# A change to a kernel

A Trainium2 kernel in Tile. Each change is traced through the code before it is run; then its result is given, and at the end why.

## The inputs

From the reference program:

~~~python
kernel_name = 'mk_conv_preact_d2_conv_nchw768_32eb48'
~~~

The reference program's inputs, by name, type and shape:

~~~text
x: float32 [2, 768, 64, 64]
L0_conv_in_proj_w: float32 [1536, 768]
L0_conv_conv_w: float32 [1536, 1, 3, 3]
L0_conv_conv_b: float32 [1536]
L0_conv_x_proj_w: float32 [56, 1536]
L0_conv_dt_w: float32 [1, 1536, 48]
L0_conv_dt_b: float32 [1, 1536]
L0_conv_A_log: float32 [1, 1536, 4]
L0_conv_D_param: float32 [1, 1536]
L0_conv_ln_g: float32 [1536]
L0_conv_ln_b: float32 [1536]
L0_conv_out_proj_w: float32 [768, 1536]
L1_conv_W_qkv: float32 [768, 768]
L1_conv_W_out: float32 [768, 768]
L1_conv_temp: float32 [12, 1]
~~~

## The kernel

This version passes the check below. Parts that the changes do not touch are left out, as marked.

~~~python
from contextlib import ExitStack
import concourse.bass as bass
import concourse.tile as tile
from concourse import mybir
from concourse._compat import with_exitstack
F32 = mybir.dt.float32
AF = mybir.ActivationFunctionType
ALU = mybir.AluOpType
AX = mybir.AxisListType
PSUM = bass.MemoryType.PSUM
DRAM = bass.MemoryType.DRAM
P = 128
NB, DM, H, W = 2, 768, 64, 64
L = H * W
DI = 2 * DM
R = DM // 16
NS = 4
RX = R + 2 * NS
KM = DM // P
KI = DI // P
G = 32
GC = DM // G
HEADS = 12
HD = DM // HEADS
EPS = 1e-5
TR = 8
TL = TR * W
NT = H // TR
NI = NB * NT
NQ0 = NI * KI
QL = 512
NQ = L // QL
NB4 = QL // P
PC_W, PC_A, PC_D, PC_CB, PC_DB, PC_G, PC_B, PC_N = 0, 9, 13, 14, 15, 16, 17, 18
EXPLN_SET = "natural_log_exp_and_others"
SILU_SET = "silu_and_others"
SOFTPLUS_SET = "softplus"
DMA_TAPS = ((0, 2, 6), (0, 2, 6), (0, 2, 6), (0, 2))
PE_TAPS = ((), (), (1,), (1, 7))
FILL_TAPS = (1,)
AHEAD = 15
BEHIND = 12
N_SLOT = AHEAD + BEHIND + 9 + 9 + 1
N_WEIGHT = 4
N_MORE = 29
N_TAIL = BEHIND + 3 + AHEAD + 2
XD2 = 64
XM = XD2 + R
# ... lines 49 to 52 left out
):
    ident, ones, eps_c = consts
    wp = ctx.enter_context(tc.tile_pool(name="l0w", bufs=1))
    right = ExitStack()
    r0 = right.enter_context(tc.tile_pool(name="l0r", bufs=1, side="right"))
    pc = wp.tile([P, KI, PC_N], F32, name="pc")
    nc.sync.dma_start(pc, pc_in)
    comb = wp.tile([P, 2, P], F32, name="comb")
    nc.sync.dma_start(comb, comb_in)
    xsum = r0.tile([P, XM], F32, name="xsum")
    nc.sync.dma_start(xsum, xsum_in)
    pick = wp.tile([2, P + 1], F32, name="pick")
    nc.sync.dma_start(pick, pick_in)
    xp_w = r0.tile([P, KI, XD2], F32, name="xp_w")
    dt_w = r0.tile([XM, KI // 2, P], F32, name="dt_w")
    neg_a = r0.tile([P, KI, NS], F32, name="neg_a")
    bias_o = wp.tile([P, KM], F32, name="bias_o")
    xscale = [wp.tile([P, KM], F32, name=f"xscale{b}") for b in range(NB)]
    xbias = [wp.tile([P, KM], F32, name=f"xbias{b}") for b in range(NB)]
    xv = [x[b].rearrange("(k p) h w -> p k (h w)", p=P) for b in range(NB)]
    gp = ctx.enter_context(tc.tile_pool(name="l0gn", bufs=1))
    st_in = [gp.tile([P, KM, L // 512, 6], F32, name="st_in")] * NB
    mv_in = [gp.tile([P, KM, 2], F32, name=f"mv_in{b}") for b in range(NB)]
    xs_bufs = [r0.tile([P, TR + 2, W + 2], F32, name=f"xs{j}") for j in range(2)]
    carry = [r0.tile([P, 2, W], F32, name=f"carry{c}") for c in range(KI)]
    state = [r0.tile([P, NS], F32, name=f"state{c}") for c in range(KI)]
    zeros = r0.tile([P, W + 2], F32, name="zeros")
# ... lines 80 to 84 left out
    xd = r0.tile([XM, TL], F32, name="xd")
    rs = wp.tile([P, TL], F32, name="rs")
    slots = [wp.tile([P, TL], F32, name=f"u{j}") for j in range(N_SLOT)]
    def take():
        return slots.pop(0)
    give = slots.append
    wst = [wp.tile([P, KM * P], F32, name=f"w{j}") for j in range(N_WEIGHT)]
    def take_w(chunks):
        return wst.pop(0).rearrange("p (k m) -> p k m", k=chunks)
    def give_w(w):
        wst.append(w.rearrange("p k m -> p (k m)"))
    wk = ctx.enter_context(tc.tile_pool(name="l0wk", bufs=2))
    psA = ctx.enter_context(tc.tile_pool(name="l0_psa", bufs=1, space=PSUM))
    psC = ctx.enter_context(tc.tile_pool(name="l0_psc", bufs=1, space=PSUM))
    psZ = ctx.enter_context(tc.tile_pool(name="l0_psz", bufs=1, space=PSUM))
    psX = ctx.enter_context(tc.tile_pool(name="l0_psx", bufs=1, space=PSUM))
    psO = ctx.enter_context(tc.tile_pool(name="l0_pso", bufs=1, space=PSUM))
    psS = ctx.enter_context(tc.tile_pool(name="l0_pss", bufs=1, space=PSUM))
    acc = psC.tile([P, 512], F32, tag="acc", name="acc_mark")
    nc.tensor.matmul(acc, ident, xs_bufs[0][:, :TR, :W], start=True, stop=True)
    pieces = {}
    def gn_load(b, v):
        k, h = divmod(v, L // 512)
        if b == 0:
            pieces[b, v] = take()
        else:
            tag, bufs = (("delta", 3), ("sq", 3), ("du", 2))[v % 8 // 3]
            pieces[b, v] = wk.tile([P, 512], F32, tag=tag, name=f"xg{b}_{v}", bufs=bufs)
        nc.sync.dma_start(pieces[b, v], xv[b][:, k, h * 512 : (h + 1) * 512])
    def gn_piece(b, v):
        k, h = divmod(v, L // 512)
        piece = pieces.pop((b, v))
        nc.vector.bn_stats(st_in[b][:, k, h, :], piece)
        if b == 0:
            give(piece)
    def gn_parts(name, mv, mean, rstd, then):
        st = {"held": []}
        def load(what):
            if what in st:
                return
            if what == "avg":
                st["held"] = [take()]
                st["avg"] = st["held"][0][:, : KM * G].rearrange("p (k g) -> p k g", g=G)
                nc.sync.dma_start(st["avg"], gavg_in)
            else:
                st["held"] = [take(), take()]
                st["sel"] = []
                for h, t in enumerate(st["held"]):
                    t = t[:G, : KM // 2 * P].rearrange("g (k p) -> g k p", p=P)
                    nc.sync.dma_start(t, gsel_in[:, h * (KM // 2) : (h + 1) * (KM // 2), :])
                    st["sel"] += [t[:, k, :] for k in range(KM // 2)]
        def done(what):
            st.pop(what)
            for t in st["held"]:
                give(t)
        def average(src):
            st["ps"] = psZ.tile([P, 512], F32, tag="pz", name=f"pg_{name}")
            for k in range(KM):
                nc.tensor.matmul(st["ps"][:G, 0:1], st["avg"][:, k, :], src[:, k : k + 1], start=(k == 0), stop=(k == KM - 1))
            done("avg")
        def groups():
            st["gs"] = gp.tile([G, 1], F32, tag="gn_g", name=f"gs_{name}")
            nc.vector.tensor_copy(st["gs"], st["ps"][:G, 0:1])
        def spread_groups():
            st["ps"] = psZ.tile([P, 512], F32, tag="pz", name=f"pb_{name}")
            for k in range(KM):
                nc.tensor.matmul(st["ps"][:, k : k + 1], st["sel"][k], st["gs"], start=True, stop=True)
            done("sel")
        d = gp.tile([P, KM], F32, tag="gn_d", name=f"d_{name}")
        def deviations():
            nc.vector.tensor_copy(mean, st["ps"][:, :KM])
            nc.vector.tensor_sub(d, mv[:, :, 0], mean)
            nc.vector.tensor_mul(d, d, d)
            nc.vector.tensor_add(d, d, mv[:, :, 1])
        def variance():
            nc.vector.tensor_scalar_add(d, st["ps"][:, :KM], EPS)
            nc.scalar.activation(d, d, AF.Sqrt)
        def end():
            nc.vector.reciprocal(rstd, d)
            then()
        nothing = lambda: None
        return [
            (lambda: load("avg"), lambda: average(mv[:, :, 0]), groups),
            (lambda: load("sel"), spread_groups, deviations),
            (lambda: load("avg"), lambda: average(d), groups),
            (lambda: load("sel"), spread_groups, variance),
            (nothing, nothing, end),
        ]
    def gn_finish(b):
        for k in range(KM):
            nc.vector.bn_aggr(mv_in[b][:, k, :], st_in[b][:, k, :, :])
        mean = gp.tile([P, KM], F32, name=f"xmean{b}")
        def then():
            nc.vector.tensor_mul(xbias[b], mean, xscale[b])
            nc.vector.tensor_scalar_mul(xbias[b], xbias[b], -1.0)
            nc.vector.tensor_scalar_mul(stats1[b][:, :, 2 * NT], mv_in[b][:, :, 0], -1.0)
        return gn_parts(f"x{b}", mv_in[b], mean, xscale[b], then)
    HM = DM // 2
    def out_weights_load(sp):
        wg = sp.tile([P, KI, DM], F32, name="wg")
        for k in range(0, KI, 3):
            nc.sync.dma_start(wg[:, k : k + 3, :], out_wT[k * P : (k + 3) * P, :].rearrange("(k p) m -> p k m", p=P))
        return wg
    def out_weights(sp, wg):
        gb = psO.tile([P, 2, 512], F32, tag="po", name="pgb")
        for e in range(2):
            for k in range(KI):
                nc.tensor.matmul(
                    gb[:2, e, :HM], pc[:, k, PC_G : PC_B + 1], wg[:, k, e * HM : (e + 1) * HM], start=(k == 0), stop=(k == KI - 1)
                )
        rows = sp.tile([2, 2, HM], F32, name="gb_rows")
        nc.scalar.copy(rows, gb[:2, :, :HM])
        rv = rows.rearrange("r e m -> r (e m)")
        pb = psS.tile([P, 512], F32, tag="st", name="pbo")
        for m in range(KM):
            nc.tensor.matmul(pb[:, m : m + 1], rv[:, m * P : (m + 1) * P], pick[:, P : P + 1], start=True, stop=True)
        nc.scalar.copy(bias_o, pb[:, :KM])
        wm = psO.tile([P, 2, 512], F32, tag="po", name="pwm")
        for e in range(2):
            nc.tensor.matmul(wm[:, e, :HM], pick[:, :P], rows[:, e, :], start=True, stop=True)
        wmean = sp.tile([P, 2, HM], F32, name="wmean")
        nc.scalar.copy(wmean, wm[:, :, :HM])
        for k in range(KI):
            nc.gpsimd.tensor_scalar_mul(wg[:, k, :], wg[:, k, :], pc[:, k, PC_G : PC_G + 1])
            nc.gpsimd.tensor_sub(wg[:, k, :], wg[:, k, :], wmean.rearrange("p e m -> p (e m)"))
    def out_weights_store(wg, k):
        nc.sync.dma_start(
            wo_dr[:, k // 3, :, k % 3, :].rearrange("q p m -> p q m"), wg[:, k, :].rearrange("p (q m) -> p q m", m=2 * P)
        )
    us, deltas, dus, sqs, tms = {}, {}, {}, {}, {}
    xts, x0s, wis, wos, pas, accs, dgs, pxs, pzs, sts, pos, xrs = {}, {}, {}, {}, {}, {}, {}, {}, {}, {}, {}, {}
    def where(n):
        i, c = divmod(n, KI)
        return i, c, i // NT, i % NT
    def load_x(i, k):
        b, t = divmod(i, NT)
        xt = take()
        n = min(TL, L - W - t * TL)
        nc.sync.dma_start(xt[:, :n], xv[b][:, k, W + t * TL : W + t * TL + n])
        if n < TL and b + 1 < NB:
            nc.sync.dma_start(xt[:, n:], xv[b + 1][:, k, : TL - n])
        xts[i, k] = xt
    def norm_x(i, k):
        b, t = divmod(i, NT)
        n = min(TL, L - W - t * TL)
        for bb, c in ((b, slice(0, n)), (b + 1, slice(n, TL))):
            if bb < NB and c.start < TL:
                nc.scalar.activation(
                    xts[i, k][:, c], xts[i, k][:, c], AF.Identity, bias=xbias[bb][:, k : k + 1], scale=xscale[bb][:, k : k + 1]
                )
    def load_wi(n):
        w = take_w(KM)
        nc.sync.dma_start(w, in_wP[n % KI])
        wis[n] = w
    def load_wo(g):
        r = g % KI
        w = take_w(3)
        nc.sync.dma_start(w, wo_dr[r // 4, r % 4])
        wos[g] = w
    def row0(n):
        if n == 0:
            x0s["tile"] = take()
            x0s[0] = x0s["tile"][:, : KM * W].rearrange("p (k w) -> p k w", w=W)
            nc.sync.dma_start(x0s[0], xv[0][:, :, :W])
            for k in range(KM):
                nc.scalar.activation(
                    x0s[0][:, k, :], x0s[0][:, k, :], AF.Identity, bias=xbias[0][:, k : k + 1], scale=xscale[0][:, k : k + 1]
                )
        p0 = psZ.tile([P, 512], F32, tag="pz", name=f"pa0_{n}")
        for k in range(KM):
            nc.tensor.matmul(p0[:, :W], wis[n][:, k, :], x0s[0][:, k, :], start=(k == 0), stop=(k == KM - 1))
        nc.scalar.copy(carry[n][:, 1, :], p0[:, :W])
        if n == KI - 1:
            give(x0s.pop("tile"))
    def in_proj(n):
        i, c, b, t = where(n)
        nn = TL if t < NT - 1 or b + 1 < NB else TL - W
        w = wis.pop(n)
        pa = psA.tile([P, 512], F32, tag="psa", name=f"pa{n}")
        for k in range(KM):
            nc.tensor.matmul(pa[:, :nn], w[:, k, :], xts[i, k][:, :nn], start=(k == 0), stop=(k == KM - 1))
        pas[n] = pa
        give_w(w)
        if c == KI - 1:
            for k in range(KM):
                give(xts.pop((i, k)))
    def in_proj_evict(n):
# ... lines 272 to 279 left out
        else:
            nc.scalar.copy(xs[:, TR + 1, :], zeros)
            if b + 1 < NB:
                nc.scalar.copy(carry[c][:, 0, :], zeros[:, :W])
                nc.scalar.copy(carry[c][:, 1, :], pa[:, (TR - 1) * W :])
    def dma_taps(a):
        return DMA_TAPS[a % 4] if a >= AHEAD else ()
    def pe_taps(a):
        return PE_TAPS[a % 4] if a >= AHEAD else FILL_TAPS
    def diag(a):
        c = a % KI
        dg = wk.tile([P, 2, P], F32, tag="dg", name=f"dg{a}")
        for q, j in enumerate(pe_taps(a)):
            nc.scalar.activation(dg[:, q, :], ident, AF.Copy, scale=pc[:, c, PC_W + j : PC_W + j + 1])
        dgs[a] = dg
    def tap_act(a):
        acc = psC.tile([P, 512], F32, tag="acc", name=f"acc{a}")
        nc.scalar.activation(
            acc.rearrange("p (h w) -> p h w", w=W), xs_bufs[a % 2][:, 1 : 1 + TR, 1 : 1 + W], AF.Copy,
            scale=pc[:, a % KI, PC_W + 4 : PC_W + 5],
        )
        accs[a] = acc
    def taps_act(a):
        xs, c = xs_bufs[a % 2], a % KI
        tms[a] = (tm_bufs[a % 2], tm_bufs[2], tm_bufs[3 + a % 2])
        for tm, j in zip(tms[a], dma_taps(a)):
            dy, dx = divmod(j, 3)
            nc.scalar.activation(
                tm.rearrange("p (h w) -> p h w", w=W), xs[:, dy : dy + TR, dx : dx + W], AF.Copy,
                scale=pc[:, c, PC_W + j : PC_W + j + 1],
            )
    def taps_dma_sum(a, q):
        nc.gpsimd.dma_start(tms[a][0], tms[a][q], accum_op=ALU.add)
    def taps_dma(a):
        nc.gpsimd.dma_start(us[a], tms.pop(a)[0], accum_op=ALU.add)
    def taps_pe(a):
        xs, dg = xs_bufs[a % 2], dgs.pop(a)
        for q, j in enumerate(pe_taps(a)):
            dy, dx = divmod(j, 3)
            nc.tensor.matmul(
                accs[a], dg[:, q, :], xs[:, dy : dy + TR, dx : dx + W], start=False, stop=(j == pe_taps(a)[-1]),
                skip_group_check=True,
            )
    def taps_dve(a):
        c = a % KI
        taps = [j for j in range(9) if j != 4 and j not in pe_taps(a) + dma_taps(a)]
        xs, acc = xs_bufs[a % 2], accs.pop(a).rearrange("p (h w) -> p h w", w=W)
        u = take()
        us[a] = u
        for j in taps:
            dy, dx = divmod(j, 3)
            dst = u.rearrange("p (h w) -> p h w", w=W) if j == taps[-1] else acc
            nc.vector.scalar_tensor_tensor(
                dst, xs[:, dy : dy + TR, dx : dx + W], pc[:, c, PC_W + j : PC_W + j + 1], acc, ALU.mult, ALU.add
            )
    def silu(a):
        nc.scalar.activation(us[a], us[a], AF.Silu, bias=pc[:, a % KI, PC_CB : PC_CB + 1])
    def x_proj_pair(a):
        i, c, b, t = where(a)
        if c == 0:
            pxs[i] = psX.tile([P, 512], F32, tag="px", name=f"px{i}")
        for e in range(2):
            nc.tensor.matmul(
                pxs[i][e * XD2 : (e + 1) * XD2, :], xp_w[:, c + e, :], us[a + e], start=(c == 0), stop=(c == KI - 2)
            )
    def x_halves(i):
        xe = take()
        nc.scalar.copy(xe, pxs.pop(i))
        pxs["halves"] = xe
    def x_sum(i):
        px = psX.tile([P, 512], F32, tag="px", name=f"pxs{i}")
        nc.tensor.matmul(px[:XM, :], xsum, pxs["halves"], start=True, stop=True)
        give(pxs.pop("halves"))
        pxs["sum"] = px
    def x_dbl(i):
        nc.scalar.copy(xd, pxs.pop("sum")[:XM, :])
        nc.sync.dma_start(bc_dr[i], xd[R : R + 2 * NS, :])
    def load_bc(i, h):
        nc.sync.dma_start(bc[:, h * NS : (h + 1) * NS, :], bc_dr[i][h * NS : (h + 1) * NS, :].partition_broadcast(P))
    def dt_pair(g):
        pz = psZ.tile([P, 2, 512], F32, tag="pz", name=f"pz{g}")
        for e in range(2):
            r = slice(e * XD2, e * XD2 + R)
            nc.tensor.matmul(pz[:, e, :], dt_w[r, (g % KI) // 2, :], xd[r, :], start=True, stop=True)
        pzs[g] = pz
    def softplus_pair(g):
        pz = pzs.pop(g)
        for e in range(2):
            deltas[g + e] = wk.tile([P, TL], F32, tag="delta", name=f"dl{g + e}", bufs=3)
            nc.scalar.activation(deltas[g + e], pz[:, e, :], AF.Softplus, bias=pc[:, (g + e) % KI, PC_DB : PC_DB + 1])
    def exps(g):
        c = g % KI
        for n in range(NS):
            nc.scalar.activation(das[g % 2][:, n, 1:], deltas[g], AF.Exp, scale=neg_a[:, c, n : n + 1])
    def du(g):
        dus[g] = wk.tile([P, TL], F32, tag="du", name=f"du{g}")
        nc.gpsimd.tensor_mul(dus[g], deltas.pop(g), us[g])
    def ysums(g, n):
        return ysum[:, n * (1 + g % 2), :]
    def sum1(g):
        da = das[g % 2]
        nc.gpsimd.tensor_add(ysum[:, 0 : 2 + g % 2 : 1 + g % 2, :], da[:, 0:2, 1:], da[:, 2:4, 1:])
    def d_times_u(g):
        nc.scalar.activation(us[g], us[g], AF.Copy, scale=pc[:, g % KI, PC_D : PC_D + 1])
    def y_dma(g, n):
        nc.gpsimd.dma_start(us[g], ysums(g, n), accum_op=ALU.add)
    def scan(g):
        i, c, b, t = where(g)
        nc.vector.tensor_mul(s[:, :, 1:], dus.pop(g).unsqueeze(1).to_broadcast([P, NS, TL]), bc[:, :NS, :])
        sf = s.rearrange("p n l -> p (n l)")
        nc.vector.tensor_tensor_scan(sf, das[g % 2].rearrange("p n l -> p (n l)"), sf, 0.0, ALU.mult, ALU.add)
    def state_in(g):
        i, c, b, t = where(g)
        nc.scalar.copy(s[:, :, 0], state[c] if t else zeros[:, :NS])
    def times_c(g):
        nc.vector.tensor_mul(das[g % 2][:, :, 1:], s[:, :, 1:], bc[:, NS:, :])
    def state_out(g):
        i, c, b, t = where(g)
        if t < NT - 1:
            nc.scalar.copy(state[c], s[:, :, TL])
    def square(g):
        sqs[g] = wk.tile([P, TL], F32, tag="sq", name=f"sq{g}", bufs=3)
        nc.scalar.activation(sqs[g], us[g], AF.Square)
    def sums_pair(g):
        i, c, b, t = where(g)
        if c == 0:
            sts[i] = psS.tile([P, 512], F32, tag="st", name=f"st{i}")
        st = sts[i]
        for j in range(4):
            e = j % 2
            src = us[g + e] if j < 2 else sqs.pop(g + e)
            nc.tensor.matmul(st[32 * j : 32 * (j + 1), :], ones[:, :32], src, start=(c == 0), stop=(c == KI - 2))
    def norm_sums(i):
        pt = wk.tile([P, TL], F32, tag="sq", name=f"pt{i}", bufs=3)
        nc.scalar.copy(pt, sts.pop(i))
        sqs["pt"] = pt
    def norm_rs(i):
        pt = sqs.pop("pt")
        pm = psZ.tile([P, 2, 512], F32, tag="pz", name=f"pm{i}")
        for e in range(2):
            nc.tensor.matmul(pm[:, e, :], comb[:, e, :], pt, start=True, stop=True)
        mu2 = wk.tile([P, TL], F32, tag="sq", name=f"mu2_{i}", bufs=3)
        nc.scalar.activation(mu2, pm[:, 0, :], AF.Square)
        return pm, mu2
    def norm_rs2(i, pm, mu2):
        nc.vector.scalar_tensor_tensor(mu2, mu2, -1.0, pm[:, 1, :], ALU.mult, ALU.add)
        nc.vector.tensor_scalar_max(mu2, mu2, 0.0)
        nc.scalar.activation(rs, mu2, AF.Ln, bias=eps_c)
        nc.scalar.activation(rs, rs, AF.Exp, scale=-0.5)
    def load_xr(g):
        i, r = (g - BEHIND) // KI, g % KI
        b, t = divmod(i, NT)
        for e in range(2):
            m = 2 * (r // 4) + e
            xr = take()
            nc.sync.dma_start(xr, xv[b][:, m, t * TL : (t + 1) * TL])
            xrs[i, m] = xr
    def out_proj(g):
# ... lines 438 to 440 left out
        if r % 4 == 0:
            pos[0] = psO.tile([P, 2, 512], F32, tag="po", name=f"po{g}")
        po = pos[0]
# ... lines 444 to 451 left out
    def out_evict(g):
        po = pos[0]
        i, r = (g - 1 - BEHIND) // KI, (g - 1) % KI
        b, t = divmod(i, NT)
        for e in range(2):
            m = 2 * (r // 4) + e
            xr = xrs[i, m]
            nc.vector.tensor_mul(po[:, e, :], po[:, e, :], rs)
            nc.vector.scalar_tensor_tensor(xr, po[:, e, :], bias_o[:, m : m + 1], xr, ALU.add, ALU.add)
            nc.sync.dma_start(x1[b][m * P : (m + 1) * P, t * TL : (t + 1) * TL], xr)
    def out_sums(g):
        i, r = (g - 3 - BEHIND) // KI, (g - 3) % KI
        b, t = divmod(i, NT)
        for e in range(2):
            m = 2 * (r // 4) + e
            xr = xrs.pop((i, m))
            junk = take()
            give(junk)
            for q, f in enumerate((AF.Identity, AF.Square)):
                nc.scalar.activation(
                    junk, xr, f, bias=stats1[b][:, m, 2 * NT : 2 * NT + 1], accum_out=stats1[b][:, m, q * NT + t : q * NT + t + 1]
                )
            give(xr)
    scale1 = [gp.tile([P, KM], F32, name=f"scale1_{b}") for b in range(NB)]
    bias1 = [gp.tile([P, KM], F32, name=f"bias1_{b}") for b in range(NB)]
    ss = [gp.tile([P, KM, NQ], F32, name=f"ss{b}") for b in range(NB)]
    x1s, w1s, pis, pits, ats, dots, phs = {}, {}, {}, {}, {}, {}, {}
    def gn_next(b):
        mv = gp.tile([P, KM, 2], F32, name=f"mv1_{b}")
        for q in range(2):
            nc.vector.tensor_reduce(mv[:, :, q], stats1[b][:, :, q * NT : (q + 1) * NT], AX.X, ALU.add)
        nc.vector.tensor_scalar_mul(mv, mv, 1.0 / L)
        sq = gp.tile([P, KM], F32, name=f"msq{b}")
        nc.vector.tensor_mul(sq, mv[:, :, 0], mv[:, :, 0])
        nc.vector.tensor_sub(mv[:, :, 1], mv[:, :, 1], sq)
        nc.vector.tensor_scalar_max(mv[:, :, 1], mv[:, :, 1], 0.0)
        nc.vector.tensor_sub(mv[:, :, 0], mv[:, :, 0], stats1[b][:, :, 2 * NT])
        mean = gp.tile([P, KM], F32, name=f"mean1_{b}")
        def then():
            nc.vector.tensor_mul(bias1[b], mean, scale1[b])
            nc.vector.tensor_scalar_mul(bias1[b], bias1[b], -1.0)
        return gn_parts(f"y{b}", mv, mean, scale1[b], then)
    def load_x1(b, j, k):
        x1s[b, j, k] = take()
        nc.sync.dma_start(x1s[b, j, k], x1[b][k * P : (k + 1) * P, j * QL : (j + 1) * QL])
    def norm_x1(b, j, k):
        nc.scalar.activation(
            x1s[b, j, k], x1s[b, j, k], AF.Identity, bias=bias1[b][:, k : k + 1], scale=scale1[b][:, k : k + 1]
        )
    def load_w1(src):
        w = take_w(KM)
        nc.sync.dma_start(w, src)
        return w
    def p1_mm(d, w, pa, ks):
        b, j, m = d
        for k in ks:
            nc.tensor.matmul(pa, w[:, k, :], x1s[b, j, k], start=(k == 0), stop=(k == KM - 1))
        if ks[-1] == KM - 1:
            give_w(w)
        if m == KM - 1 and ks[-1] == KM - 1:
            for k in range(KM):
                give(x1s.pop((b, j, k)))
    def p1_evict(d, pa):
        b, j, m = d
        w = take()
        nc.scalar.copy(w, pa)
        nc.scalar.activation(pa, pa, AF.Square, accum_out=ss[b][:, m, j : j + 1])
        w1s[b, m, j] = w
    def p3_load(d):
        b, j, m = d
        xr = take()
        nc.sync.dma_start(xr, x1[b][m * P : (m + 1) * P, j * QL : (j + 1) * QL])
        return load_w1(woutP[m]), xr
    def p3_scale(d, w):
        nc.gpsimd.tensor_mul(w, w, ats[d[0]].unsqueeze(2).to_broadcast([P, KM, P]))
    def p3_mm(d, w, po, ks):
        b, j, m = d
        for k in ks:
            nc.tensor.matmul(po, w[:, k, :], w1s[b, k, j], start=(k == 0), stop=(k == KM - 1))
        if ks[-1] == KM - 1:
            give_w(w)
        if m == KM - 1 and ks[-1] == KM - 1:
            for k in range(KM):
                give(w1s.pop((b, k, j)))
    def p3_evict(d, po, xr):
        b, j, m = d
        nc.vector.tensor_add(xr, po, xr)
        nc.sync.dma_start(out[b][m * P : (m + 1) * P, j * QL : (j + 1) * QL], xr)
        give(xr)
# ... lines 541 to 549 left out
    def next_x1(d):
        at = TILES1.index(d[:2]) + 1
        return [TILES1[at] + (k,) for k in range(d[2] + 1)] if at < len(TILES1) else []
    def half_a():
# ... lines 554 to 567 left out
        bank, tag = ((psA, "psa"), (psC, "acc"))[p % 2]
        cur["ps"] = bank.tile([P, 512], F32, tag=tag, name=f"mm{p}")
        (p1_mm if kind == "p1" else p3_mm)(d, ready[p][0], cur["ps"], range(3))
    def half_b():
        p = cur["p"]
        kind, d = order[p]
        (p1_mm if kind == "p1" else p3_mm)(d, ready[p][0], cur["ps"], range(3, KM))
        if kind == "p1":
            p1_evict(d, cur["ps"])
            for t in cur["new"]:
                norm_x1(*t)
        else:
            p3_evict(d, cur["ps"], ready[p][1])
        ready[p] = None
        cur["p"] += 1
    def product(n=1):
        for _ in range(n):
            half_a()
            half_b()
    def squares(b, j):
        for m in range(KM):
            w2 = take()
            nc.scalar.activation(w2, w1s[b, m, j], AF.Square)
            sqs[b, j, m] = w2
    def head_weights(b):
        nrm = gp.tile([P, KM], F32, name=f"nrm{b}")
        nc.vector.tensor_reduce(nrm, ss[b], AX.X, ALU.add)
        nc.vector.tensor_scalar_max(nrm, nrm, 1e-24)
        nc.vector.reciprocal(nrm, nrm)
        nc.vector.tensor_mul(nrm, nrm, temp)
        nc.vector.tensor_mul(gcol, hcol, nrm.unsqueeze(2).to_broadcast([P, KM, 32]))
    def head_rows(b, j):
        pr = psX.tile([P, 512], F32, tag="px", name=f"pr{b}_{j}")
        for m in range(KM):
            w2 = sqs.pop((b, j, m))
            r = 32 * (m % 4)
            nc.tensor.matmul(pr[r : r + 32, :], gcol[:, m, :], w2, start=(m < 4), stop=(m in (2, 3, 4, 5)))
            give(w2)
        lt = wk.tile([P, QL], F32, tag="du", name=f"lt{b}_{j}", bufs=2)
        nc.scalar.copy(lt, pr)
        pits["lt"] = lt
    def head_columns(b, j):
        pl = psX.tile([P, 512], F32, tag="px", name=f"pl{b}_{j}")
        plv = pl[:, : NB4 * HEADS].rearrange("p (q h) -> p q h", h=HEADS)
        lt = pits.pop("lt")
        for q in range(NB4):
            nc.tensor.matmul(plv[:, q, :], lt[:, q * P : (q + 1) * P], hsel, start=True, stop=True)
        pis["l"] = plv
    def softmax_a(b, j):
        plv = pis.pop("l")
        mx = small.tile([P, NB4], F32, tag="mx", name=f"mx{b}_{j}")
        nc.vector.tensor_reduce(mx, plv, AX.X, ALU.max)
        e = small.tile([P, NB4, HEADS], F32, tag="e", name=f"e{b}_{j}")
        nc.vector.tensor_sub(e, plv, mx.unsqueeze(2).to_broadcast([P, NB4, HEADS]))
        nc.scalar.activation(e, e, AF.Exp)
        pis["e"] = e
    def softmax_b(b, j):
        e = pis.pop("e")
        sm = small.tile([P, NB4], F32, tag="sm", name=f"sm{b}_{j}")
# ... lines 627 to 632 left out
        pt = psS.tile([P, 512], F32, tag="st", name=f"pt{b}_{j}")
# ... lines 634 to 637 left out
        pit = wk.tile([P, QL], F32, tag="delta", name=f"pit{b}_{j}", bufs=3)
        nc.scalar.copy(pit, pt)
        pits[b, j] = pit
    def spread(b, j, ms):
        for m in ms:
            if m in (0, 4):
                pits["z"] = psZ.tile([P, 2, 512], F32, tag="pz", name=f"ppz{b}_{j}_{m}")
            if m == 2:
                pits["o"] = psO.tile([P, 2, 512], F32, tag="po", name=f"ppo{b}_{j}")
            pb = pits["o" if m in (2, 3) else "z"][:, m % 2, :]
            r = 32 * (m % 4)
            nc.tensor.matmul(pb, esel[r : r + HEADS, m, :], pits[b, j][r : r + HEADS, :], start=True, stop=True)
            pits[b, j, m] = pb
    def times_pi(b, j, ms):
        for m in ms:
            w, v = w1s[b, m, j], take()
            nc.vector.tensor_mul(v, pits.pop((b, j, m)), w)
            w1s[b, m, j] = v
            pis[b, j, m] = w
    def pi_sums(b, j, ms):
        for m in ms:
            w = pis.pop((b, j, m))
            nc.vector.tensor_tensor_reduce(w, w1s[b, m, j], w, 1.0, 0.0, ALU.mult, ALU.add, dots[b][:, m, j : j + 1])
            give(w)
    def attention(b, lead, more):
        dots[b] = gp1.tile([P, KM, NQ], F32, name=f"dots{b}")
        phs[b] = gp1.tile([P, NQ, HEADS], F32, name=f"ph{b}")
# ... lines 665 to 692 left out
        ph = gp1.tile([P, HEADS], F32, name=f"phs{b}")
        nc.vector.tensor_reduce(ph, phs[b].rearrange("p j h -> p h j"), AX.X, ALU.add)
        product()
        pp = psS.tile([P, 512], F32, tag="st", name=f"pp{b}")
        nc.tensor.matmul(pp[:, :HEADS], ones, ph, start=True, stop=True)
        ppv = pp[:, :HEADS].rearrange("p (m e) -> p m e", e=2)
        rp = gp1.tile([P, KM], F32, name=f"rp{b}")
# ... lines 700 to 703 left out
        at = gp1.tile([P, KM], F32, name=f"at{b}")
# ... lines 705 to 707 left out
        nc.vector.reciprocal(at, at)
        nc.vector.tensor_scalar_mul(at, at, -1.0)
        ats[b] = at
        product(more)
    norms = {}
    N_PIECE = KM * (L // 512)
    PER_STEP = 3
    with tc.manual_schedule():
        for v in range(N_PIECE):
            gn_load(0, v)
            gn_piece(0, v)
        for k in range(KM):
            load_x(0, k)
        load_wi(0)
        nc.sync.dma_start(xp_w, xp_wP)
        nc.sync.dma_start(dt_w, dt_wP)
        for load, pe, dve in gn_finish(0):
            load()
            pe()
            dve()
        for k in range(KM):
            norm_x(0, k)
        nc.scalar.activation(neg_a, pc[:, :, PC_A : PC_A + NS], AF.Exp)
        nc.scalar.mul(neg_a, neg_a, -1.0)
        def step(g, prep=None):
            a, n = g + AHEAD, g + AHEAD + 2
            v = n
            do_b, do_c = 0 <= g < NQ0, BEHIND <= g < NQ0 + BEHIND
            if n + 1 < NQ0:
                load_wi(n + 1)
            elif NQ0 <= n + 1 < NQ0 + N_TAIL:
                wis[n + 1] = load_w1(qkvP[(n + 1) % KM])
            if BEHIND <= g + 1 < NQ0 + BEHIND:
                load_wo(g + 1)
            if do_c and g % 4 == 3:
                load_xr(g)
            if n < KI:
                row0(n)
            for q in range(v * PER_STEP, min((v + 1) * PER_STEP, N_PIECE)):
                gn_load(1, q)
            xd_now = g % KI == KI - 2 and 0 <= g // KI + 1 < NI
            if xd_now:
                x_halves(g // KI + 1)
# ... lines 751 to 754 left out
            elif n < NQ0 + N_TAIL:
                pas[n] = psA.tile([P, 512], F32, tag="psa", name=f"pq{n}")
# ... lines 757 to 763 left out
            if 0 <= a < NQ0:
                taps_dve(a)
            if BEHIND < g <= NQ0 + BEHIND and (g - BEHIND) % 4 == 0:
                out_evict(g)
            for q in range((v - 1) * PER_STEP, min(v * PER_STEP, N_PIECE)):
                if q >= 0:
                    gn_piece(1, q)
            if BEHIND + 2 < g and (g - BEHIND) % 4 == 2:
                out_sums(g)
            if 0 <= a + 1 < NQ0:
# ... lines 774 to 802 left out
            elif n < NQ0 + N_TAIL:
                d = P1[n - NQ0][1]
                p1_evict(d, pas.pop(n))
                for k in {2: [0], 3: [1], 4: [2], 5: [3, 4, 5]}.get(d[2], []):
                    load_x1(0, d[1] + 1, k)
                for k in {3: [0], 4: [1], 5: [2, 3, 4, 5]}.get(d[2], []):
                    norm_x1(0, d[1] + 1, k)
            if AHEAD <= a + 1 < NQ0:
                taps_act(a + 1)
            if 0 <= g - 3 < NQ0:
                square(g - 3)
            rs_now = g % KI == 3 and BEHIND < g < NQ0 + BEHIND
            if rs_now:
                norm_sums(g // KI - 1)
# ... lines 817 to 820 left out
            late_tap = AHEAD <= a < NQ0 and len(dma_taps(a)) > 2
            if late_tap:
                taps_dma_sum(a, 2)
            if 0 <= g - 1 < NQ0:
# ... lines 825 to 827 left out
            if AHEAD <= a < NQ0 and not late_tap:
                taps_dma(a)
            if AHEAD <= a + 1 < NQ0:
                taps_dma_sum(a + 1, 1)
            if late_tap:
                taps_dma(a)
            if do_b:
# ... lines 835 to 861 left out
            if prep:
                prep()
            if do_silu:
                for q in range(0, 4, 2):
                    x_proj_pair(a - 4 + q)
            if (v - 1) * PER_STEP == N_PIECE:
                norms[g + 2] = gn_finish(1)
            if g == NQ0 // NB + 2 * KI:
                norms[g + 2] = gn_next(0)
# ... lines 871 to 874 left out
        with tc.tile_pool(name="l0st", bufs=1, side="right") as sp:
            wg = out_weights_load(sp)
            for g in range(-AHEAD - 2, -1):
                step(g, (lambda: out_weights(sp, wg)) if g == -AHEAD + 5 else None)
                if g >= -AHEAD + 7:
                    for k in ((g + AHEAD - 7) * 2, (g + AHEAD - 7) * 2 + 1):
                        if k < KI:
                            out_weights_store(wg, k)
        late = right.enter_context(tc.tile_pool(name="l0l", bufs=1, side="right"))
        bc = late.tile([P, 2 * NS, TL], F32, name="bc")
        ysum = late.tile([P, 3, TL], F32, name="ysum")
        tm_bufs = [late.tile([P, TL], F32, name=f"tm{j}") for j in range(5)]
        das = [late.tile([P, NS, TL + 1], F32, name=f"da{j}") for j in range(2)]
        for da in das:
            nc.gpsimd.memset(da[:, :, 0], 0.0)
        s = late.tile([P, NS, TL + 1], F32, name="s")
# ... lines 891 to 893 left out
        gp1 = ctx.enter_context(tc.tile_pool(name="l1c", bufs=1, side="right"))
        small = ctx.enter_context(tc.tile_pool(name="l1k", bufs=2, side="right"))
        slots += [gp1.tile([P, TL], F32, name=f"v{j}") for j in range(N_MORE)]
        temp = gp1.tile([P, KM], F32, name="temp")
        nc.sync.dma_start(temp, temp_c)
        hcol = gp1.tile([P, KM, 32], F32, name="hcol")
        nc.sync.dma_start(hcol, hcol_in)
        gcol = gp1.tile([P, KM, 32], F32, name="gcol")
        hsel = gp1.tile([P, HEADS], F32, name="hsel")
        nc.sync.dma_start(hsel, hsel_in)
        esel = gp1.tile([P, KM, P], F32, name="esel")
        nc.sync.dma_start(esel, esel_in)
        pi4 = [gp1.tile([P, NB4, 4, 32], F32, name=f"pi4_{j}") for j in range(2)]
# ... lines 907 to 910 left out
        for load, pe, dve in gn_next(1):
# ... lines 912 to 923 left out
):
    nc = tc.nc
    keep = ctx.enter_context(tc.tile_pool(name="keep", bufs=1))
    dram = ctx.enter_context(tc.tile_pool(name="dram", bufs=1, space=DRAM))
    x1 = [dram.tile([DM, L], F32, name=f"x1_{b}") for b in range(NB)]
    stats1 = [keep.tile([P, KM, 2 * NT + 1], F32, name=f"stats1_{b}") for b in range(NB)]
    ident = keep.tile([P, P], F32, name="ident")
    nc.sync.dma_start(ident, ident_in)
    ones = keep.tile([P, P], F32, name="ones")
    nc.vector.memset(ones, 1.0)
    eps_c = keep.tile([P, 1], F32, name="eps_c")
    nc.vector.memset(eps_c, EPS)
    consts = (ident, ones, eps_c)
    wo_dr = dram.tile([KM // 2, KI // 3, P, 3, 2 * P], F32, name="wo_dr")
    bc_dr = [dram.tile([2 * NS, TL], F32, name=f"bc_dr{i}") for i in range(NI)]
# ... lines 939 to 942 left out
def kernel(**inputs):
# ... lines 944 to 946 left out
    a = {k: np.asarray(v) for k, v in inputs.items()}
    def rows(v, n):
        return v.reshape(KI, P, n).transpose(1, 0, 2)
    p0 = "L0_conv_"
    pc = np.concatenate(
        [
            rows(a[p0 + "conv_w"], 9),
            rows(a[p0 + "A_log"], NS),
            rows(a[p0 + "D_param"], 1),
            rows(a[p0 + "conv_b"], 1),
# ... lines 957 to 967 left out
    gsel[ch // GC, ch] = 1.0
    comb = np.zeros((P, 2, P), np.float32)
    comb[[0, 32], 0, :] = 1.0 / DI
    comb[[64, 96], 1, :] = 1.0 / DI
    pick = np.zeros((2, P + 1), np.float32)
    pick[0, :P] = 1.0 / DI
    pick[1, P] = 1.0
    hcol = np.zeros((P, KM, 32), np.float32)
    for m in range(KM):
        hcol[np.arange(P), m, 2 * m + np.arange(P) // HD] = 1.0
    hd = np.arange(HEADS)
    hsel = np.zeros((P, HEADS), np.float32)
# ... lines 980 to 983 left out
    def by_chunk(w):
        return w.T.reshape(KM, P, -1, P).transpose(2, 1, 0, 3)
# ... lines 986 to 1019 left out
    args = {
        k: nc.dram_tensor(k, v.shape, mybir.dt.from_np(v.dtype), kind="ExternalInput").ap() for k, v in arrays.items()
    }
    out = nc.dram_tensor("out", (NB, DM, H, W), F32, kind="ExternalOutput").ap()
# ... lines 1024 to 1028 left out
~~~

## The check

Each version is built for the chip and then run in the instruction-level simulator with its race detector on. The run must end, and the outputs must be finite and agree with the reference within bounds. A version can fail by a data race, a semaphore race, a deadlock, NaN or inf, wrong values, a read of memory that it has not written, or a refusal by the build. The simulator fills memory that was never written with NaN and refuses most reads of bytes that still belong to an earlier tile. Tile gives a tile its slot at its first write; tiles of one tag take their slots in the order in which the code first writes them, while other ready work may be reordered; a deadlock over slots is found when the kernel is built.

## Change 1, to the kernel above

~~~diff
--- before.py
+++ after.py
@@ -37,7 +37,7 @@
 SOFTPLUS_SET = "softplus"
 DMA_TAPS = ((0, 2, 6), (0, 2, 6), (0, 2, 6), (0, 2))
 PE_TAPS = ((), (), (1,), (1, 7))
-FILL_TAPS = (1,)
+FILL_TAPS = (0, 2)
 AHEAD = 15
 BEHIND = 12
 N_SLOT = AHEAD + BEHIND + 9 + 9 + 1
@@ -61,8 +61,6 @@
     nc.sync.dma_start(comb, comb_in)
     xsum = r0.tile([P, XM], F32, name="xsum")
     nc.sync.dma_start(xsum, xsum_in)
-    pick = wp.tile([2, P + 1], F32, name="pick")
-    nc.sync.dma_start(pick, pick_in)
     xp_w = r0.tile([P, KI, XD2], F32, name="xp_w")
     dt_w = r0.tile([XM, KI // 2, P], F32, name="dt_w")
     neg_a = r0.tile([P, KI, NS], F32, name="neg_a")
@@ -103,9 +101,11 @@
     acc = psC.tile([P, 512], F32, tag="acc", name="acc_mark")
     nc.tensor.matmul(acc, ident, xs_bufs[0][:, :TR, :W], start=True, stop=True)
     pieces = {}
+    N_PIECE = KM * (L // 512)
+    N_EARLY = (N_PIECE, N_PIECE // 2)
     def gn_load(b, v):
         k, h = divmod(v, L // 512)
-        if b == 0:
+        if v < N_EARLY[b]:
             pieces[b, v] = take()
         else:
             tag, bufs = (("delta", 3), ("sq", 3), ("du", 2))[v % 8 // 3]
@@ -115,28 +115,29 @@
         k, h = divmod(v, L // 512)
         piece = pieces.pop((b, v))
         nc.vector.bn_stats(st_in[b][:, k, h, :], piece)
-        if b == 0:
+        if v < N_EARLY[b]:
             give(piece)
-    def gn_parts(name, mv, mean, rstd, then):
-        st = {"held": []}
+    def gn_parts(name, mv, mean, rstd, then, keep=False):
+        st, held = {}, {"avg": [], "sel": []}
         def load(what):
             if what in st:
                 return
             if what == "avg":
-                st["held"] = [take()]
-                st["avg"] = st["held"][0][:, : KM * G].rearrange("p (k g) -> p k g", g=G)
+                held["avg"] = [take()]
+                st["avg"] = held["avg"][0][:, : KM * G].rearrange("p (k g) -> p k g", g=G)
                 nc.sync.dma_start(st["avg"], gavg_in)
             else:
-                st["held"] = [take(), take()]
+                held["sel"] = [take(), take()]
                 st["sel"] = []
-                for h, t in enumerate(st["held"]):
+                for h, t in enumerate(held["sel"]):
                     t = t[:G, : KM // 2 * P].rearrange("g (k p) -> g k p", p=P)
                     nc.sync.dma_start(t, gsel_in[:, h * (KM // 2) : (h + 1) * (KM // 2), :])
                     st["sel"] += [t[:, k, :] for k in range(KM // 2)]
         def done(what):
-            st.pop(what)
-            for t in st["held"]:
-                give(t)
+            if not keep:
+                st.pop(what)
+                for t in held[what]:
+                    give(t)
         def average(src):
             st["ps"] = psZ.tile([P, 512], F32, tag="pz", name=f"pg_{name}")
             for k in range(KM):
@@ -162,6 +163,9 @@
         def end():
             nc.vector.reciprocal(rstd, d)
             then()
+            if keep:
+                for t in held["avg"] + held["sel"]:
+                    give(t)
         nothing = lambda: None
         return [
             (lambda: load("avg"), lambda: average(mv[:, :, 0]), groups),
@@ -170,43 +174,43 @@
             (lambda: load("sel"), spread_groups, variance),
             (nothing, nothing, end),
         ]
-    def gn_finish(b):
+    def gn_aggregate(b):
         for k in range(KM):
             nc.vector.bn_aggr(mv_in[b][:, k, :], st_in[b][:, k, :, :])
+    def gn_finish(b):
         mean = gp.tile([P, KM], F32, name=f"xmean{b}")
         def then():
             nc.vector.tensor_mul(xbias[b], mean, xscale[b])
             nc.vector.tensor_scalar_mul(xbias[b], xbias[b], -1.0)
             nc.vector.tensor_scalar_mul(stats1[b][:, :, 2 * NT], mv_in[b][:, :, 0], -1.0)
-        return gn_parts(f"x{b}", mv_in[b], mean, xscale[b], then)
-    HM = DM // 2
-    def out_weights_load(sp):
-        wg = sp.tile([P, KI, DM], F32, name="wg")
-        for k in range(0, KI, 3):
-            nc.sync.dma_start(wg[:, k : k + 3, :], out_wT[k * P : (k + 3) * P, :].rearrange("(k p) m -> p k m", p=P))
-        return wg
-    def out_weights(sp, wg):
+        return gn_parts(f"x{b}", mv_in[b], mean, xscale[b], then, keep=(b == 0))
+    def out_weights_load(wg, k):
+        nc.sync.dma_start(wg[:, k : k + 3, :], out_wT[k * P : (k + 3) * P, :].rearrange("(k p) m -> p k m", p=P))
+    MG = 2 * P
+    def out_weights_rows(wg, rows):
         gb = psO.tile([P, 2, 512], F32, tag="po", name="pgb")
-        for e in range(2):
-            for k in range(KI):
+        for k in range(KI):
+            for j in range(KM // 2):
                 nc.tensor.matmul(
-                    gb[:2, e, :HM], pc[:, k, PC_G : PC_B + 1], wg[:, k, e * HM : (e + 1) * HM], start=(k == 0), stop=(k == KI - 1)
+                    gb[32 * j : 32 * j + 2, 0, :MG], pc[:, k, PC_G : PC_B + 1], wg[:, k, j * MG : (j + 1) * MG],
+                    start=(k == 0), stop=(k == KI - 1),
                 )
-        rows = sp.tile([2, 2, HM], F32, name="gb_rows")
-        nc.scalar.copy(rows, gb[:2, :, :HM])
-        rv = rows.rearrange("r e m -> r (e m)")
+        for j in range(KM // 2):
+            nc.scalar.copy(rows[32 * j : 32 * j + 2, :], gb[32 * j : 32 * j + 2, 0, :MG])
+    def out_weights_mean(rows, wmean, pick):
         pb = psS.tile([P, 512], F32, tag="st", name="pbo")
-        for m in range(KM):
-            nc.tensor.matmul(pb[:, m : m + 1], rv[:, m * P : (m + 1) * P], pick[:, P : P + 1], start=True, stop=True)
+        wm = psO.tile([P, 2, 512], F32, tag="po", name="pwm")
+        for j in range(KM // 2):
+            for e in range(2):
+                m = 2 * j + e
+                nc.tensor.matmul(pb[:, m : m + 1], rows[:, e * P : (e + 1) * P], pick[:, j, P : P + 1], start=True, stop=True)
+            nc.tensor.matmul(wm[:, j // 2, j % 2 * MG : (j % 2 + 1) * MG], pick[:, j, :P], rows, start=True, stop=True)
+        nc.scalar.copy(wmean[:, : 2 * MG], wm[:, 0, :])
+        nc.scalar.copy(wmean[:, 2 * MG :], wm[:, 1, :MG])
         nc.scalar.copy(bias_o, pb[:, :KM])
-        wm = psO.tile([P, 2, 512], F32, tag="po", name="pwm")
-        for e in range(2):
-            nc.tensor.matmul(wm[:, e, :HM], pick[:, :P], rows[:, e, :], start=True, stop=True)
-        wmean = sp.tile([P, 2, HM], F32, name="wmean")
-        nc.scalar.copy(wmean, wm[:, :, :HM])
-        for k in range(KI):
-            nc.gpsimd.tensor_scalar_mul(wg[:, k, :], wg[:, k, :], pc[:, k, PC_G : PC_G + 1])
-            nc.gpsimd.tensor_sub(wg[:, k, :], wg[:, k, :], wmean.rearrange("p e m -> p (e m)"))
+    def out_weights_scale(wg, wmean, k):
+        nc.scalar.activation(wg[:, k, :], wg[:, k, :], AF.Copy, scale=pc[:, k, PC_G : PC_G + 1])
+        nc.gpsimd.tensor_sub(wg[:, k, :], wg[:, k, :], wmean)
     def out_weights_store(wg, k):
         nc.sync.dma_start(
             wo_dr[:, k // 3, :, k % 3, :].rearrange("q p m -> p q m"), wg[:, k, :].rearrange("p (q m) -> p q m", m=2 * P)
@@ -241,15 +245,16 @@
         w = take_w(3)
         nc.sync.dma_start(w, wo_dr[r // 4, r % 4])
         wos[g] = w
+    def load_x0():
+        x0s["tile"] = take()
+        x0s[0] = x0s["tile"][:, : KM * W].rearrange("p (k w) -> p k w", w=W)
+        nc.sync.dma_start(x0s[0], xv[0][:, :, :W])
+    def norm_x0():
+        for k in range(KM):
+            nc.vector.tensor_scalar(
+                x0s[0][:, k, :], x0s[0][:, k, :], xscale[0][:, k : k + 1], xbias[0][:, k : k + 1], ALU.mult, ALU.add
+            )
     def row0(n):
-        if n == 0:
-            x0s["tile"] = take()
-            x0s[0] = x0s["tile"][:, : KM * W].rearrange("p (k w) -> p k w", w=W)
-            nc.sync.dma_start(x0s[0], xv[0][:, :, :W])
-            for k in range(KM):
-                nc.scalar.activation(
-                    x0s[0][:, k, :], x0s[0][:, k, :], AF.Identity, bias=xbias[0][:, k : k + 1], scale=xscale[0][:, k : k + 1]
-                )
         p0 = psZ.tile([P, 512], F32, tag="pz", name=f"pa0_{n}")
         for k in range(KM):
             nc.tensor.matmul(p0[:, :W], wis[n][:, k, :], x0s[0][:, k, :], start=(k == 0), stop=(k == KM - 1))
@@ -283,9 +288,9 @@
                 nc.scalar.copy(carry[c][:, 0, :], zeros[:, :W])
                 nc.scalar.copy(carry[c][:, 1, :], pa[:, (TR - 1) * W :])
     def dma_taps(a):
-        return DMA_TAPS[a % 4] if a >= AHEAD else ()
+        return DMA_TAPS[a % 4] if a >= AHEAD else FILL_TAPS
     def pe_taps(a):
-        return PE_TAPS[a % 4] if a >= AHEAD else FILL_TAPS
+        return PE_TAPS[a % 4] if a >= AHEAD else ()
     def diag(a):
         c = a % KI
         dg = wk.tile([P, 2, P], F32, tag="dg", name=f"dg{a}")
@@ -301,7 +306,7 @@
         accs[a] = acc
     def taps_act(a):
         xs, c = xs_bufs[a % 2], a % KI
-        tms[a] = (tm_bufs[a % 2], tm_bufs[2], tm_bufs[3 + a % 2])
+        tms[a] = (tm_bufs[a % 2], tm_bufs[2], tm_bufs[3 + a % 2]) if a >= AHEAD else (take(), take())
         for tm, j in zip(tms[a], dma_taps(a)):
             dy, dx = divmod(j, 3)
             nc.scalar.activation(
@@ -310,8 +315,13 @@
             )
     def taps_dma_sum(a, q):
         nc.gpsimd.dma_start(tms[a][0], tms[a][q], accum_op=ALU.add)
+        if a < AHEAD:
+            give(tms[a][q])
     def taps_dma(a):
-        nc.gpsimd.dma_start(us[a], tms.pop(a)[0], accum_op=ALU.add)
+        tm = tms.pop(a)[0]
+        nc.gpsimd.dma_start(us[a], tm, accum_op=ALU.add)
+        if a < AHEAD:
+            give(tm)
     def taps_pe(a):
         xs, dg = xs_bufs[a % 2], dgs.pop(a)
         for q, j in enumerate(pe_taps(a)):
@@ -710,31 +720,40 @@
         ats[b] = at
         product(more)
     norms = {}
-    N_PIECE = KM * (L // 512)
-    PER_STEP = 3
+    at = [0, 2, 3, 5, 6, 8, 9, 11, 12, 14, 15, 17, 18, 20, 21, 23, 24]
+    by_step = [range(N_PIECE // 2 + p, N_PIECE // 2 + q) for p, q in zip(at, at[1:])]
     with tc.manual_schedule():
         for v in range(N_PIECE):
             gn_load(0, v)
             gn_piece(0, v)
+        gn_aggregate(0)
+        parts = gn_finish(0)
+        for load, pe, dve in parts[:2]:
+            load()
         for k in range(KM):
             load_x(0, k)
         load_wi(0)
+        load_x0()
+        for v in range(N_EARLY[1]):
+            gn_load(1, v)
+        load_wi(1)
         nc.sync.dma_start(xp_w, xp_wP)
         nc.sync.dma_start(dt_w, dt_wP)
-        for load, pe, dve in gn_finish(0):
-            load()
+        for load, pe, dve in parts:
             pe()
             dve()
+        norm_x0()
         for k in range(KM):
             norm_x(0, k)
-        nc.scalar.activation(neg_a, pc[:, :, PC_A : PC_A + NS], AF.Exp)
-        nc.scalar.mul(neg_a, neg_a, -1.0)
+        for v in range(N_EARLY[1]):
+            gn_piece(1, v)
         def step(g, prep=None):
             a, n = g + AHEAD, g + AHEAD + 2
             v = n
             do_b, do_c = 0 <= g < NQ0, BEHIND <= g < NQ0 + BEHIND
             if n + 1 < NQ0:
-                load_wi(n + 1)
+                if n + 1 not in wis:
+                    load_wi(n + 1)
             elif NQ0 <= n + 1 < NQ0 + N_TAIL:
                 wis[n + 1] = load_w1(qkvP[(n + 1) % KM])
             if BEHIND <= g + 1 < NQ0 + BEHIND:
@@ -743,7 +762,7 @@
                 load_xr(g)
             if n < KI:
                 row0(n)
-            for q in range(v * PER_STEP, min((v + 1) * PER_STEP, N_PIECE)):
+            for q in by_step[v] if v < len(by_step) else ():
                 gn_load(1, q)
             xd_now = g % KI == KI - 2 and 0 <= g // KI + 1 < NI
             if xd_now:
@@ -765,9 +784,8 @@
                 taps_dve(a)
             if BEHIND < g <= NQ0 + BEHIND and (g - BEHIND) % 4 == 0:
                 out_evict(g)
-            for q in range((v - 1) * PER_STEP, min(v * PER_STEP, N_PIECE)):
-                if q >= 0:
-                    gn_piece(1, q)
+            for q in by_step[v - 1] if 0 < v <= len(by_step) else ():
+                gn_piece(1, q)
             if BEHIND + 2 < g and (g - BEHIND) % 4 == 2:
                 out_sums(g)
             if 0 <= a + 1 < NQ0:
@@ -807,7 +825,7 @@
                     load_x1(0, d[1] + 1, k)
                 for k in {3: [0], 4: [1], 5: [2, 3, 4, 5]}.get(d[2], []):
                     norm_x1(0, d[1] + 1, k)
-            if AHEAD <= a + 1 < NQ0:
+            if 0 <= a + 1 < NQ0:
                 taps_act(a + 1)
             if 0 <= g - 3 < NQ0:
                 square(g - 3)
@@ -818,16 +836,16 @@
                 sum1(g - 1)
             if do_b:
                 du(g)
-            late_tap = AHEAD <= a < NQ0 and len(dma_taps(a)) > 2
+            late_tap = 0 <= a < NQ0 and len(dma_taps(a)) > 2
             if late_tap:
                 taps_dma_sum(a, 2)
             if 0 <= g - 1 < NQ0:
                 y_dma(g - 1, 0)
             if 0 <= g - 2 < NQ0:
                 y_dma(g - 2, 1)
-            if AHEAD <= a < NQ0 and not late_tap:
+            if 0 <= a < NQ0 and not late_tap:
                 taps_dma(a)
-            if AHEAD <= a + 1 < NQ0:
+            if 0 <= a + 1 < NQ0:
                 taps_dma_sum(a + 1, 1)
             if late_tap:
                 taps_dma(a)
@@ -864,7 +882,8 @@
             if do_silu:
                 for q in range(0, 4, 2):
                     x_proj_pair(a - 4 + q)
-            if (v - 1) * PER_STEP == N_PIECE:
+            if v == len(by_step) + 1:
+                gn_aggregate(1)
                 norms[g + 2] = gn_finish(1)
             if g == NQ0 // NB + 2 * KI:
                 norms[g + 2] = gn_next(0)
@@ -873,13 +892,25 @@
             if g + 2 in norms:
                 norms[g + 2][0][0]()
         with tc.tile_pool(name="l0st", bufs=1, side="right") as sp:
-            wg = out_weights_load(sp)
-            for g in range(-AHEAD - 2, -1):
-                step(g, (lambda: out_weights(sp, wg)) if g == -AHEAD + 5 else None)
-                if g >= -AHEAD + 7:
-                    for k in ((g + AHEAD - 7) * 2, (g + AHEAD - 7) * 2 + 1):
-                        if k < KI:
-                            out_weights_store(wg, k)
+            wg = sp.tile([P, KI, DM], F32, name="wg")
+            rows = sp.tile([P, MG], F32, name="gb_rows")
+            nc.vector.memset(rows, 0.0)
+            wmean = sp.tile([P, DM], F32, name="wmean")
+            pick = sp.tile([P, KM // 2, P + 1], F32, name="pick")
+            nc.sync.dma_start(pick, pick_in)
+            first = -AHEAD - 2
+            ready_w = {7: (0, 1), 8: (2, 3), 9: (4,), 11: (5, 6), 12: (7, 8), 13: (9, 10), 15: (11,)}
+            prep = {4: lambda: out_weights_rows(wg, rows), 5: lambda: out_weights_mean(rows, wmean, pick)}
+            for v in range(AHEAD + 1):
+                if v < 4:
+                    out_weights_load(wg, 3 * v)
+                step(first + v, prep.get(v))
+                if v == 0:
+                    nc.scalar.activation(neg_a, pc[:, :, PC_A : PC_A + NS], AF.Exp)
+                    nc.scalar.mul(neg_a, neg_a, -1.0)
+                for k in ready_w.get(v, ()):
+                    out_weights_scale(wg, wmean, k)
+                    out_weights_store(wg, k)
         late = right.enter_context(tc.tile_pool(name="l0l", bufs=1, side="right"))
         bc = late.tile([P, 2 * NS, TL], F32, name="bc")
         ysum = late.tile([P, 3, TL], F32, name="ysum")
@@ -969,9 +1000,10 @@
     comb = np.zeros((P, 2, P), np.float32)
     comb[[0, 32], 0, :] = 1.0 / DI
     comb[[64, 96], 1, :] = 1.0 / DI
-    pick = np.zeros((2, P + 1), np.float32)
-    pick[0, :P] = 1.0 / DI
-    pick[1, P] = 1.0
+    pick = np.zeros((P, KM // 2, P + 1), np.float32)
+    for j in range(KM // 2):
+        pick[32 * j, j, :P] = 1.0 / DI
+        pick[32 * j + 1, j, P] = 1.0
     hcol = np.zeros((P, KM, 32), np.float32)
     for m in range(KM):
         hcol[np.arange(P), m, 2 * m + np.arange(P) // HD] = 1.0
~~~

### Trace

1. Hunks in order.
- `FILL_TAPS` becomes (0, 2).
- `pick` leaves `wp`.
- `N_EARLY` = (48, 24): batch 1 pieces 0–23 use `take()` slots.
- `gn_parts` gains `keep` and a `held` list per table.
- `gn_aggregate` is split from `gn_finish`.
- `out_weights` is split: `gb` (psO bank 0, partitions 0/32/64), `rows` [128,256], `pb` (psS), `wm` (psO), `wmean` [128,768], scaling on ScalarE.
- `load_x0`/`norm_x0` leave `row0`, the norm now on VectorE.
- Fill steps use DMA taps and no PE taps, with taken slots as `tms`.
- The prologue is reordered; `by_step` replaces `PER_STEP`; tap guards start at 0.
- The `l0st` loop is rewritten; `neg_a` moves behind step 0.
- Host `pick` becomes [128,3,129].

2. Shared `st_in`. `[gp.tile(...)] * NB` is one tile for both batches. Can batch 1 overwrite statistics before batch 0 has aggregated them? `gn_aggregate(0)` directly follows the 48 batch 0 pieces, and the first `gn_piece(1, v)` stands after `norm_x`. The write follows the read in code on one tracked tile, so Tile orders them. `mv_in[0]` is written before `average(mv[:, :, 0])` reads it.

3. Batch 1 coverage. Early pieces are 0–23. `at` has 17 entries, giving 16 ranges: `by_step[0]` = 24,25; `[1]` = 26; `[4]` = 30,31; `[14]` = 45,46; `[15]` = 47. Loads come at step v, `bn_stats` at v+1, the last at v=16. `gn_aggregate(1)` runs at v = 17, the step that `(v-1)*3 == 48` gave before. All 48 entries are rewritten before it.

4. Tag slots. The tag is `v % 8 // 3`: 24–26 delta (3 bufs), 27–29 sq (3), 30–31 du (2). Does a load wait on a slot whose reader comes later in code? A tag's next run begins at least 5 pieces on: 32 (step 5) reuses the slot of 24, read at step 1; 38 (step 9) reuses that of 30, read at step 5. Piece 47 is read at v=16 (g=-1), and `du(g)` begins under `do_b` at g=0. No cycle forms.

5. `keep=True`. `parts[:2]` load "avg" (1 slot) and "sel" (2 slots). `done` pops nothing, so parts 3 and 4 still find `st["avg"]` and `st["sel"]` although the loop no longer calls `load()`. `end` gives the three slots back once. With `keep=False`, `held[what]` is refilled at each load and given in `done`, one give per take.

6. Slot count, `N_SLOT` = 15+12+9+9+1 = 46. The prologue holds 3 + 6 (`load_x`) + 1 (`x0`) + 24 = 34. After it 7 remain held. In the fill the peak is at most 15 `us`, 12 `xts`, 3 `tms`, `x0`, `xe` and 2 group-norm slots, which is 34. `slots.pop(0)` meets a non-empty list. The `load_x` calls for later tiles lie in the part of `step` that is left out; 12 is two tiles' worth.

7. Weights. `load_wi(0)` and `load_wi(1)` take 2 of 4. At n=0, 1 is in `wis` and is skipped; `in_proj` pops `wis[n]` only at its own step, so n=1 loads 2 normally. No double load.

8. Fill taps. Steps run g = -17..-2, as `range(-AHEAD - 2, -1)` did; a = g+15, n = a+2.
- g=-16: a+1=0, `taps_act(0)` reads `xs_bufs[0]` for n=0, projected at g=-17, and writes two taken slots with taps 0 and 2. `taps_dma_sum(0, 1)` adds the second into the first and gives it.
- g=-15: `taps_dve(0)` covers taps 1,3,5,6,7,8 on top of tap 4 and writes `us[0]`. `late_tap` is false (length 2), so `taps_dma(0)` adds the sum. All nine taps count once.
- g=-2: `taps_act(14)` still uses `take()`, so `tm_bufs` is not needed before it exists.
- g=-1: `taps_act(15)` uses `tm_bufs`; `taps_dma(14)` gives its slot.
Each give follows the DMA that reads the slot, and the next taker writes the same tile object, so the reuse is a tracked dependency. Accumulating DMAs are issued from GpSimd, as the Trainium skill ("DMA: Bandwidth & Descriptors") requires; their operands are in SBUF. The calls of `diag`, `taps_pe` and `silu` are in left-out lines of `step`; in the printed bodies an empty `pe_taps` emits no instruction.

9. psC written-bits. `taps_pe` uses `start=False` onto ScalarE-written data. With the fill matmuls gone, are the bits set at the first use, a=18? The `acc_mark` matmul wrote all 128×512 elements of that bank, and only ScalarE and VectorE write it in between. These leave the bits alone, so tap 1 accumulates.

10. `out_weights_rows`. Three groups are open at once in bank 0 of `gb`, each with `start` at k=0. Does j=1's start clear j=0's bits? The Trainium skill ("PSUM — Partial Sum Buffer") states that the first matmul clears bits only in the quadrants it writes, and that different column tiles may share a bank. The outputs start at partitions 0, 32 and 64, three quadrants, all with full K=128. The groups are independent. `wg` chunks 0–11 are loaded at v=0..3, before the prep at v=4. The copies read exactly the 2×256 elements written per quadrant.

11. `out_weights_mean`. The matmuls read all 128 partitions of `rows`, of which six are copied; `nc.vector.memset(rows, 0.0)` covers the rest, so no NaN enters. `pb[:, m]` = `rows[32j+1, e*128+p]`, the beta sum for column 256j+128e+p = 128m+p. `wm` receives `rows[32j, :]/DI`: j=0 in [0, 0:256], j=1 in [0, 256:512], j=2 in [1, 0:256]. The start of j=1 clears bits but not j=0's data, and nothing accumulates. The two copies fill `wmean` columns 0–511 and 512–767 in order. `wm` takes the single "po" slot after the `gb` copies of v=4, which are earlier in code.

12. Scaling. `ready_w` lists k = 0..11 once each, from v=7, after both preps. ScalarE scales in place, GpSimd subtracts `wmean` in SBUF, then the store follows. The last store is at g=-2; `load_wo` starts at g+1=12.

13. Remaining checks. `norm_x0` computes x·scale+bias with two fp32 pointer scalars, after `end` wrote both and before `row0(0)`. `neg_a` is written after v=0; its reader `exps` needs `das`, created after the loop. In `l0st`, `rows` falls from 3072 to 1024 bytes and `pick` adds 1548, while `wp` loses 516, so space shrinks. The new list `at` is only shadowed by locals in `next_x1` and `attention`. Any use of the table-set names lies in left-out lines.

14. Weighing. No step reached a race, an unwritten read, a slot cycle or a wrong index. The riskiest new access is the interleaved accumulation into one bank, closed by the quadrant offsets in `gb[32 * j : 32 * j + 2, 0, :MG]`; next is the full-height read of `rows`, closed by its memset. The remaining doubt is the left-out part of `step`. The version is expected to pass.

Verdict before the run: it passes the check (chance of passing: 85 in 100).

### Result

The version passed the check.

## Why change 1 passed

A near version failed with a data race:

~~~text
PsumBankConflict: PSUM bank conflict (core 0): PE WRITE(pbo_709) and the earlier PE WRITE(pbo_709) both use PSUM bank 7, partitions 0-31, and nothing orders them: the earlier instruction is PE instruction #135 and engine PE is only synchronized with PE instructions through #121. PSUM collision: two Tensor Engine matmuls from different row tiles (stationary operands at SBUF partitions 0 and 32, tiling mode 32x128) write the same PSUM bank quadrant (partitions 0-127 and 0-127) without ordering. The PE array runs different row tiles of one tiling mode concurrently; on trn2 this is NRT error 1004 (PSUM_COLLISION) at 4 or more fp32 columns per matmul and silently wrong sums at 1-2 columns.
[cut]
~~~

From that version to this one (the hunks that bear on the fault; one other is left out):

~~~diff
--- before.py
+++ after.py
@@ -200,13 +198,12 @@
         for j in range(KM // 2):
             nc.scalar.copy(rows[32 * j : 32 * j + 2, :], gb[32 * j : 32 * j + 2, 0, :MG])
-    def out_weights_mean(rows, wmean):
+    def out_weights_mean(rows, wmean, pick):
         pb = psS.tile([P, 512], F32, tag="st", name="pbo")
         wm = psO.tile([P, 2, 512], F32, tag="po", name="pwm")
         for j in range(KM // 2):
-            r = slice(32 * j, 32 * j + 2)
             for e in range(2):
                 m = 2 * j + e
-                nc.tensor.matmul(pb[:, m : m + 1], rows[r, e * P : (e + 1) * P], pick[r, P : P + 1], start=True, stop=True)
-            nc.tensor.matmul(wm[:, j // 2, j % 2 * MG : (j % 2 + 1) * MG], pick[r, :P], rows[r, :], start=True, stop=True)
+                nc.tensor.matmul(pb[:, m : m + 1], rows[:, e * P : (e + 1) * P], pick[:, j, P : P + 1], start=True, stop=True)
+            nc.tensor.matmul(wm[:, j // 2, j % 2 * MG : (j % 2 + 1) * MG], pick[:, j, :P], rows, start=True, stop=True)
         nc.scalar.copy(wmean[:, : 2 * MG], wm[:, 0, :])
         nc.scalar.copy(wmean[:, 2 * MG :], wm[:, 1, :MG])
@@ -898,8 +895,11 @@
             wg = sp.tile([P, KI, DM], F32, name="wg")
             rows = sp.tile([P, MG], F32, name="gb_rows")
+            nc.vector.memset(rows, 0.0)
             wmean = sp.tile([P, DM], F32, name="wmean")
+            pick = sp.tile([P, KM // 2, P + 1], F32, name="pick")
+            nc.sync.dma_start(pick, pick_in)
             first = -AHEAD - 2
             ready_w = {7: (0, 1), 8: (2, 3), 9: (4,), 11: (5, 6), 12: (7, 8), 13: (9, 10), 15: (11,)}
-            prep = {4: lambda: out_weights_rows(wg, rows), 5: lambda: out_weights_mean(rows, wmean)}
+            prep = {4: lambda: out_weights_rows(wg, rows), 5: lambda: out_weights_mean(rows, wmean, pick)}
             for v in range(AHEAD + 1):
                 if v < 4:
@@ -1001,7 +1001,8 @@
     comb[[0, 32], 0, :] = 1.0 / DI
     comb[[64, 96], 1, :] = 1.0 / DI
-    pick = np.zeros((P, P + 1), np.float32)
-    pick[0::32, :P] = 1.0 / DI
-    pick[1::32, P] = 1.0
+    pick = np.zeros((P, KM // 2, P + 1), np.float32)
+    for j in range(KM // 2):
+        pick[32 * j, j, :P] = 1.0 / DI
+        pick[32 * j + 1, j, P] = 1.0
     hcol = np.zeros((P, KM, 32), np.float32)
     for m in range(KM):
~~~

The weakest place is `out_weights_mean`, where six matmuls write one PSUM bank, `pb`, each across all 128 partitions. The rule comes from the Trainium skill ("PSUM — Partial Sum Buffer"): different row tiles must not write the same bank and quadrant at once, while different column tiles may share a bank on disjoint partitions. The message states the row-tile half of this rule.

The near version sliced both operands with `r = slice(32 * j, 32 * j + 2)`. That put the stationary operand `rows[r, e * P : (e + 1) * P]` at partition 0 for j=0 and at partition 32 for j=1. These are the two row tiles the message names for `pbo_709` in bank 7, so the pair is a j=0 and a j=1 matmul. Each writes one column, where the message and the skill both give silently wrong sums on trn2.

This version reads `rows[:, e * P : (e + 1) * P]` and `pick[:, j, P : P + 1]` at full height. Every matmul starts at partition 0 with K=128, so queue order is enough. The per-j planes of `pick` now select the row. `nc.vector.memset(rows, 0.0)` writes the 122 partitions that the copies skip; no full-height version without it is shown. The pass is a simulator result and settles nothing about the chip.

The trace in hindsight. The forecast was right. Step 11 decided it: it saw that the matmuls read all 128 partitions of `rows` and that the memset covers the uncopied ones. It did not ask whether the writes into `pb` come from different row tiles, the fault of the near version; step 10 made that check ("all with full K=128") for `gb` only, and step 14 ranked `gb` riskiest. Step 9 is false in one number: the first `taps_pe` matmuls come at a=15, not a=18, because 15 >= `AHEAD` and `PE_TAPS[15 % 4]` is (1, 7); its argument about the written-bits holds there as well. Steps 6, 8 and 9 rested on left-out lines of `step`: the peak of 34 slots and the calls of `diag`, `taps_pe` and `silu`. The result settles these for the simulator: the slot list sufficed and the fill taps gave right values.

To carry over. When a change makes several matmuls write one PSUM bank, compare the start partitions of their SBUF operands: slices at 0, 32 and 64 are different row tiles and, in one tiling mode and with nothing that orders them, collide in a shared quadrant. If full-height operands are used instead, check that every partition they read has been written.
